# A change to a kernel

A Trainium2 kernel in raw Bass. Each change is traced through the code before it is run; then its result is given, and at the end why.

## The inputs

The reference program's inputs, by name, type and shape:

~~~text
x: float32 [50000, 128]
src: int32 [25000]
dst: int32 [25000]
edge_type_32: int32 [25000]
edge_weight: float32 [25000]
L0_gnn_Wk: float32 [128, 128]
L0_gnn_bk: float32 [128]
L0_gnn_Wq: float32 [128, 128]
L0_gnn_bq: float32 [128]
L0_gnn_Wv: float32 [128, 128]
L0_gnn_bv: float32 [128]
L0_gnn_rel_att: float32 [8, 16]
L0_gnn_rel_msg: float32 [8, 16, 16]
L1_gnn_w_loop: float32 [128, 128]
L1_gnn_w_bases: float32 [8, 128, 128]
L1_gnn_w_rel_coef: float32 [32, 8]
L1_gnn_att_l_w: float32 [1, 128]
L1_gnn_w_bias: float32 [128]
L1_gnn_bn_gamma: float32 [128]
L1_gnn_bn_beta: float32 [128]
~~~

## The kernel

This version passes the check below. Parts that the changes do not touch are left out, as marked.

~~~python
from contextlib import ExitStack, contextmanager
import concourse.bass as bass
from concourse import mybir
ALU = mybir.AluOpType
ACT = mybir.ActivationFunctionType
AX = mybir.AxisListType
F32 = mybir.dt.float32
BF16 = mybir.dt.bfloat16
I32 = mybir.dt.int32
NODES = 50000
EDGES = 25000
D = 128
HEADS = 8
DK = D // HEADS
RELS = 32
BASES = 8
P = 128
T = -(-EDGES // P)
G = 4
NG = T // G
UNROLL = 4
CH = 8
# ... lines 23 to 25 left out
FIX = T + 1
PIECES = [7] * 6 + [4, 2, 1]
NC = len(PIECES)
PIECE_ENDS = [sum(PIECES[:n + 1]) for n in range(NC)]
PIECE_FROM = [0] + PIECE_ENDS[:-1]
PIECE_W = [G * n for n in PIECES]
W = max(PIECE_W)
KV = 4
XS = 3
LEAD = 3
# ... lines 36 to 42 stand in the diff
DRAIN = 4
FILL = 8
SMALL_STEPS = NG + 2
FETCH_AT = NG - 5
ACROSS_AT = NG + 20
TINY = 1e-30
# ... lines 49 to 52 left out
assert PIECE_ENDS[-1] == NG and NG * G == T and NG % UNROLL == 1 and NCH == NG and (NCH - 1) * CHUNK + LASTP * CH == NODES
# ... lines 54 to 59 left out
        self.last = isinstance(i, int) and self.g == NG - 1
        self.np = LASTP if self.last else P
# ... lines 62 to 71 left out
        for _ in range(n):
# ... lines 73 to 98 left out
class LoopChain:
    def __init__(self, eng, sem, per, turn):
        self.eng, self.sem, self.per, self.turn, self.n = eng, sem, per, turn, 0
    def __call__(self, ins, wait=True):
        self.n += 1
        ins.then_inc(self.sem, 1)
        if wait:
            self.wait(self.n)
    def wait(self, n):
        self.eng.wait_ge(self.sem, self.turn * self.per + n)
    def end(self):
        assert self.n == self.per, (self.n, self.per)
def program(nc, x, src, dst, near, rel, ew, wk, wk_t, bk, wq_t, bq, wv, bv, rel_att, rel_msg, w_loop, w_bases,
# ... lines 112 to 117 left out
    def sb(name, shape, dt=F32, c=ctx):
        return c.enter_context(nc.sbuf_tensor(name, shape, dt))
    with ctx:
        rows = sb("rows", [P, T + 2, D])
        ident = sb("ident", [P, P])
        ones_row = sb("ones_row", [1, P])
        ones_col = sb("ones_col", [P, 1])
        carried_by = sb("carried_by", [P, P])
# ... lines 126 to 151 left out
        coef = sb("coef", [P, T, BASES])
# ... lines 153 to 163 left out
        base_att = sb("base_att", [D, BASES])
# ... lines 165 to 168 left out
        logits_fix = sb("logits_fix", [P, BASES])
        dst_logits = sb("dst_logits", [P, T, BASES])
# ... lines 171 to 188 left out
def row_stats_steps(nc, st, part, np, x, n):
    s, p = st[0:np, 0:n, :], part[0:np]
    tt = nc.vector.tensor_tensor
    def rows(a, b):
# ... lines 193 to 205 left out
    (rows, combine, square), finish = row_stats_steps(nc, st, part, np, x, n)
# ... lines 207 to 210 left out
def split3(nc, m, link, out, x, t):
    f, b = t
    n = x.shape[-1]
    f, b, pick = f[:, 0:n], b[:, :, 0:n], m["ident"]
    cp, tt = nc.vector.tensor_copy, nc.vector.tensor_tensor
# ... lines 216 to 223 left out
def setup(nc, m):
    (dst_x, cont, more, pen_cont, pen_more, stops, in_first, in_last, inside, pen_first, pen_last, head_end, valid,
     apart, same, pen_same, ident) = (m[n] for n in (
        "dst_x", "cont", "more", "pen_cont", "pen_more", "stops", "in_first", "in_last", "inside", "pen_first",
        "pen_last", "head_end", "valid", "apart", "same", "pen_same", "ident"))
    gather_idx, scatter_idx, carried_by, rows = m["gather_idx"], m["scatter_idx"], m["carried_by"], m["rows"]
    ends_dram = nc.dram_tensor("ends_dram", [P, 2], F32).ap()
    with ExitStack() as c:
        new_sem = c.enter_context(phase_sems(nc))
        def sb(name, shape, dt=F32):
            return c.enter_context(nc.sbuf_tensor(name, shape, dt))
# ... lines 235 to 256 left out
        ps = c.enter_context(nc.psum_tensor("ps_setup", [P, 3, 512], F32))
        s_zero, s_blocks, s_edges, s_weights = sem("s_zero"), sem("s_blocks"), sem("s_edges"), sem("s_weights")
        s_pool, s_pool_done, s_dve, s_mm = (sem(n) for n in ("s_pool", "s_pool_done", "s_dve", "s_mm"))
# ... lines 260 to 263 left out
        def _(sp):
# ... lines 265 to 291 left out
        def _(act):
# ... lines 293 to 300 left out
        def _(pool):
# ... lines 302 to 312 left out
            nc.gpsimd.memset(ident[:, :], 0.0).then_inc(s_pool, 1)
# ... lines 314 to 319 left out
        def _(dve):
            link = Chain(dve, s_dve)
            ts, tt, cp = nc.vector.tensor_scalar, nc.vector.tensor_tensor, nc.vector.tensor_copy
# ... lines 323 to 329 left out
            cp(ends[:, 1:2], edge_i[:, 1, T - 1:T]).then_inc(s_ends, 1)
# ... lines 331 to 390 left out
            nc.vector.tensor_reduce(m["base_att"][:, :], base_tmp[:, :].rearrange("i (b o) -> i b o", b=BASES),
                                    AX.X, ALU.add)
# ... lines 393 to 398 left out
        def _(pe):
# ... lines 400 to 402 left out
            mm = nc.tensor.matmul
            mm(ps[:, 0, 0:D], m["ones_row"][:, :], att_row[:, :], start=True, stop=True)
            mm(ps[:, 1, 0:D], wv_nat[:, :], msg_blocks[:, :], start=True, stop=True)
            mm(ps[0:3, 2, 0:D], bv_col[:, :].to_broadcast([D, 3]), msg_blocks[:, :], start=True, stop=True)\
                .then_inc(s_mm, 1)
class Count:
# ... lines 409 to 414 left out
    def wait(self, n):
        self.eng.wait_ge(self.sem, n)
def row_at(rows, t):
    return rows[:, 1 + t, :]
def piece_of(g):
    return sum(g >= e for e in PIECE_ENDS)
def plan_sums():
# ... lines 422 to 428 stand in the diff
def plan_dense():
    plan, d = {}, LEAD
    for i in range(NG):
        n = 2 - i % 2 if i < FIRST_STEP else i % 2
        if d < NG and n:
            plan[i] = tuple(range(d, min(d + n, NG)))
            d += n
    assert d >= NG
# ... lines 437 to 444 left out
assert len(TURNED) == len(STEP_AT)
# ... lines 446 to 454 left out
def flow0(nc, m):
    rows, ident, att, coef = m["rows"], m["ident"], m["att"], m["coef"]
    gather_idx, scatter_idx = m["gather_idx"], m["scatter_idx"]
    scale = float(DK) ** -0.5
    with ExitStack() as c:
        new_sem = c.enter_context(phase_sems(nc))
        def sb(name, shape, dt=F32):
            return c.enter_context(nc.sbuf_tensor(f"{name}_f", shape, dt))
        def sem(name):
            return new_sem(f"{name}_f")
        def sems(name, n=2):
            return [sem(f"{name}{k}_") for k in range(n)]
        ends = sb("gathered", [P, 2, 2, G, D])
        ends_t = sb("gathered_t", [P, 2, 2, G * P])
# ... lines 469 to 477 left out
        grown = sb("grown", [P, HEADS, W + 1])
# ... lines 479 to 483 left out
        mine = sb("mine", [P, 2, 2, HEADS + 1])
# ... lines 485 to 497 left out
        tail = sb("tail", [P, D])
        head = sb("head", [P, D])
        ps_t = [c.enter_context(nc.psum_tensor(f"ps_t{b}_f", [P, G * P], F32)) for b in range(2)]
        ps_qkv = c.enter_context(nc.psum_tensor("ps_qkv_f", [P, 10, 2, P], F32))
        ps_s = c.enter_context(nc.psum_tensor("ps_s_f", [P, 512], F32))
# ... lines 503 to 506 left out
        src_in, dst_in, saved = (sems(n) for n in ("src_in", "dst_in", "saved"))
        q_done, q_used = sem("q_done"), sem("q_used")
        kv_done, v_copied, k_used = (sems(n, KV) for n in ("kv_done", "v_copied", "k_used"))
        t_full, t_free = sems("t_full"), sems("t_free")
        x_in, x_out = sems("x_in", XS), sems("x_out", XS)
        x_stats, x_sd_ready, x_scale, x_normed, s_dve, s_att, s_grown, s_exp, s_weights = (sem(n) for n in (
            "x_stats", "x_sd_ready", "x_scale", "x_normed", "dve", "att", "grown", "exp", "weights"))
        xd_in, kept = sems("xd_in", 4), sems("kept", 4)
# ... lines 515 to 517 left out
        s_mine, s_all, s_part, s_part_exp, s_deg, s_tail, s_scaled, s_carried, s_head, s_saved, sent, s_cleared = (
            sem(n) for n in ("mine", "all", "part", "part_exp", "deg", "tail", "scaled", "carried", "head",
# ... lines 520 to 528 left out
        def _(pool):
# ... lines 530 to 566 left out
        def _(sp):
# ... lines 568 to 584 left out
            sp.dma_start(m["sums_table"][:, 0, :], rows[:, 0, :]).then_inc(kept_first, 16)
            def clear(d):
                np = x_part(d)
# ... lines 588 to 613 left out
            sp.dma_start(m["xd_kept"][1][:, T, :], rows[:, FIX, :]).then_inc(s_saved, 16)
# ... lines 615 to 617 left out
        def _(pe):
            mm = nc.tensor.matmul
# ... lines 620 to 714 left out
        def _(act):
# ... lines 716 to 729 left out
            def x_normalise(d, j0, j1):
                s, np = d % XS, x_part(d)
# ... lines 732 to 745 left out
            def deviation(g, n):
                act.wait_ge(stats_ready, g + 1)
                nc.scalar.activation(sd[:, g % 2, 0:n], mv[:, g % 2, 1, 0:n], ACT.Sqrt, bias=m["eps_col"][:, :],
                                     scale=1.0 / D).then_inc(sd_ready, 1)
# ... lines 750 to 775 left out
            for i in range(LAST_TURN + 1):
                k, spread = TURNED.get(i), DENSE_AT.get(i - 1, ())
                turned = k is not None and within(k - 2) is not None
# ... lines 779 to 813 left out
        def _(dve):
            tt, ts, stt, cp = (nc.vector.tensor_tensor, nc.vector.tensor_scalar, nc.vector.scalar_tensor_tensor,
                               nc.vector.tensor_copy)
            scan = nc.vector.tensor_tensor_scan
            mark = Count(dve, s_dve)
            link = lambda ins: mark.wait(mark(ins))
# ... lines 820 to 823 left out
            def x_measure(d):
                s, np = d % XS, x_part(d)
# ... lines 826 to 830 left out
            def x_scales(d):
                e, np = d % XM, x_part(d)
# ... lines 833 to 843 left out
            def scores(i, h):
                s = i % 2
                b, n = (2 * i + h) % KV, (2 * i + h) // KV
                if h == 0:
                    dve.wait_ge(q_used, i + 1)
                dve.wait_ge(v_copied[b], n + 1)
                q = q_sb[:, s, 2 * h:2 * h + 2, :]
                tt(q, q, ps_kv[b][:, :, 0:D], ALU.mult).then_inc(k_used[b], 1)
                dve.wait_ge(k_used[b], n + 1)
                t = G * i + 2 * h
                nc.vector.tensor_reduce(att[:, :, t:t + 2].rearrange("p h j -> p j h"),
                                        q.rearrange("p j (h d) -> p j h d", h=HEADS), AX.X, ALU.add)\
                    .then_inc(s_att, 1)
            def weights_begin(n):
                a, b, s, w = G * PIECE_FROM[n], G * PIECE_ENDS[n], n % 2, PIECE_W[n]
                dve.wait_ge(s_att, 2 * PIECE_ENDS[n])
                for h in range(HEADS):
                    last = scan(tops[:, s, h, 0:w], m["pen_cont"][:, a:b], att[:, h, a:b],
                                0.0 if n == 0 else tops[:, 1 - s, h, PIECE_W[n - 1] - 1:PIECE_W[n - 1]],
                                ALU.add, ALU.max)
                link(last)
                for h in range(HEADS):
                    last = scan(top[:, h, 0:w][:, ::-1], m["pen_more_c"][:, a:b][:, ::-1], tops[:, s, h, 0:w][:, ::-1],
                                0.0, ALU.add, ALU.max)
                link(last)
                tt(grown[:, :, 0:w], att[:, :, a:b], top[:, :, 0:w], ALU.subtract)
                if n == 0:
                    nc.vector.memset(grown[:, :, w], 0.0).then_inc(s_grown, 1)
                else:
                    link(tt(grown[:, :, w], tops[:, 1 - s, :, PIECE_W[n - 1] - 1], top[:, :, 0], ALU.subtract))
                    ts(grown[:, :, w], grown[:, :, w], 0.0, None, ALU.min).then_inc(s_grown, 1)
            def weights_end(n):
                a, b, s, w = G * PIECE_FROM[n], G * PIECE_ENDS[n], n % 2, PIECE_W[n]
                dve.wait_ge(s_exp, n + 1)
                if n > 0:
                    link(tt(kept_part[:, :], grown[:, :, w], totals[:, 1 - s, :, PIECE_W[n - 1] - 1], ALU.mult))
                for h in range(HEADS):
                    last = scan(totals[:, s, h, 0:w], m["cont"][:, a:b], grown[:, h, 0:w],
                                0.0 if n == 0 else kept_part[:, h:h + 1], ALU.mult, ALU.add)
                link(last)
                link(tt(top[:, :, 0:w], totals[:, s, :, 0:w], over_heads(m["stops_c"][:, a:b], HEADS), ALU.mult))
                for h in range(HEADS):
                    last = scan(top[:, h, 0:w][:, ::-1], m["more_c"][:, a:b][:, ::-1], top[:, h, 0:w][:, ::-1], 0.0,
                                ALU.mult, ALU.add)
                link(last)
                link(nc.vector.reciprocal(top[:, :, 0:w], top[:, :, 0:w]))
                if n > 0:
                    tt(handed[:, n, :], kept_part[:, :], top[:, :, 0], ALU.mult)
                tt(att[:, :, a:b], grown[:, :, 0:w], top[:, :, 0:w], ALU.mult).then_inc(s_weights, 1)
                dve.wait_ge(s_weights, n + 1)
                for q, x in enumerate((tops, totals)):
                    link(tt(grown[:, :, 0:w], x[:, s, :, 0:w], over_heads(m["head_end"][:, a:b], HEADS), ALU.mult))
                    link(nc.vector.tensor_reduce(head_parts[:, q, n, :], grown[:, :, 0:w], AX.X, ALU.add))
# ... lines 897 to 908 left out
            def across_begin():
# ... lines 910 to 915 left out
                cp(mine[:, 0, 1, 0:HEADS], tops[:, s, :, PIECE_W[-1] - 1]).then_inc(s_mine, 1)
# ... lines 917 to 919 left out
                tt(part[:, :, :], mine[:, 0, :, 0:HEADS], whole[:, 0, :, 0:HEADS], ALU.subtract).then_inc(s_part, 1)
            def across_end():
# ... lines 922 to 929 left out
                cp(mine[:, 1, 1, HEADS:HEADS + 1], deg[:, T - 1:T]).then_inc(s_mine, 1)
# ... lines 931 to 963 left out
            def sum_step(k):
                t, p, pp = (within(k - n) for n in range(3))
                if t is not None:
                    if t in PIECE_FROM:
                        dve.wait_ge(s_weights, piece_of(t) + 1)
# ... lines 969 to 982 left out
                if pp is not None:
                    mark.wait(scaled)
                    shift_of(pp, G)
                if p is not None:
                    mark.wait(z_done)
                    parts, finish = row_stats_steps(nc, st[:, p % 2, :, :], mv[:, p % 2, :, :], P, z[:, p % 4, :, :], G)
                for j in range(G):
                    if t is not None:
                        if j == 0:
                            mark.wait(weighed)
                        else:
                            dve.wait_ge(summed, G * t + j)
                        stt(row_at(rows, G * t + j), before, m["cont"][:, G * t + j:G * t + j + 1],
                            row_at(rows, G * t + j), ALU.mult, ALU.add).then_inc(summed, 1)
# ... lines 997 to 999 left out
                    elif p is not None:
                        mark.wait(step_done)
# ... lines 1002 to 1010 left out
                if p is not None:
                    mark.wait(step_done)
# ... lines 1013 to 1017 left out
            for i in range(LAST_TURN):
# ... lines 1019 to 1036 left out
                if STEP_AT.get(i) == NG - 1:
                    dve.wait_ge(summed, G * NG)
                    cp(tail[:, :], rows[:, T, :]).then_inc(s_tail, 1)
                    dve.wait_ge(s_tail, 1)
                    tt(of_heads(tail[:, :]), of_heads(tail[:, :]),
                       part[:, 1, :].unsqueeze(2).to_broadcast([P, HEADS, DK]), ALU.mult).then_inc(s_scaled, 1)
# ... lines 1043 to 1045 left out
            dve.wait_ge(s_carried, 1)
            link(tt(rows[:, FIX, :], ps_qkv[:, 0, 0, :], head[:, :], ALU.add))
            mark.wait(residual(NG, rows[:, FIX:FIX + 1, :], 1))
            row_stats(nc, link, st[:, NG % 2, :, :], mv[:, NG % 2, :, :], P, z[:, NG % 4, :, :], 1)\
                .then_inc(stats_ready, 1)
            mark.wait(scale_of(NG, 1))
            shift_of(NG, 1)
            dve.wait_ge(small_full, SMALL_STEPS + 1)
            ts(m["logits_fix"][:, :], ps_s[:, 0:BASES], m["valid"][:, T:T + 1], None, ALU.mult)
def flow1(nc, m):
    rows, ident, coef = m["rows"], m["ident"], m["coef"]
    gather_idx, scatter_idx, dst_logits = m["gather_idx"], m["scatter_idx"], m["dst_logits"]
    score, weight = m["att"][:, 0, :], m["att"][:, 1, :]
    with ExitStack() as c:
        new_sem = c.enter_context(phase_sems(nc))
        def sb(name, shape, dt=F32):
            return c.enter_context(nc.sbuf_tensor(f"{name}_g", shape, dt))
        def sem(name):
            return new_sem(f"{name}_g")
        def sems(name, n=2):
            return [sem(f"{name}{k}_") for k in range(n)]
        def ps(name, shape):
# ... lines 1068 to 1074 stand in the diff
        odd = sb("odd", [P, 2, D])
        tops = sb("tops", [P, 2, W])
        top = sb("top", [P, W])
        grown = sb("grown", [P, W + 1])
        totals = sb("totals", [P, 2, W])
        kept_part = sb("kept_part", [P, 1])
        handed = sb("handed", [P, NC])
        head_parts = sb("head_parts", [P, 2, NC])
        mine = sb("mine", [P, 2, 2])
        whole = sb("whole", [P, 2, 2])
        own = sb("own", [P, 2])
        part = sb("part", [P, 2])
        tmp = sb("tmp", [P, 2 * P])
        tail = sb("tail", [P, D])
        head = sb("head", [P, D])
        xd = sb("xd", [P, 4, G, D])
# ... lines 1091 to 1106 stand in the diff
            "bases", "by_turned", "by_sb", "l_carried", "dve", "ones", "summed", "grown", "exp", "weights"))
        s_mine, s_all, s_part, s_part_exp, s_scaled, s_carried, s_head, s_fix, s_stats, sent = (sem(n) for n in (
# ... lines 1109 to 1114 stand in the diff
            return LASTP if d == NG - 1 else P
        def turns_of(k, n=2):
            return len(range(k, NG, n))
        @block.gpsimd
        def _(pool):
            def scatter(col):
                nc.gpsimd.indirect_dma_start(
                    out=m["delta_table"][:, :],
                    out_offset=bass.IndirectOffsetOnAxis(ap=scatter_idx[:, col:col + 1], axis=0),
                    in_=rows[:, 1 + col, :], in_offset=None, bounds_check=NODES - 1, oob_is_err=False,
# ... lines 1125 to 1130 left out
            for i in range(NG):
                if i >= 4:
                    pool.wait_ge(turned[i % 2], i // 2 - 1)
                for j in range(G):
# ... lines 1135 to 1137 left out
                    ).then_inc(fetched[i % 4], 16)
# ... lines 1139 to 1143 left out
            nc.gpsimd.indirect_dma_start(
                out=head[:, :], out_offset=None, in_=m["sums_table"].rearrange("p t d -> (p t) d"),
                in_offset=bass.IndirectOffsetOnAxis(ap=m["head_idx"][:, 0:1], axis=0),
            ).then_inc(s_head, 16)
            pool.wait_ge(s_fix, 1)
# ... lines 1149 to 1151 left out
        def _(sp):
            def load_x(d):
                if d >= 2:
                    sp.wait_ge(grammed[d % 2], d // 2)
                sp.dma_start(xg[0:x_part(d), d % 2, :, 0:D], m["x1_table"][d * CHUNK:d * CHUNK + x_part(d) * CH, :]
                             .rearrange("(p j) d -> p j d", j=CH)).then_inc(x_in[d % 2], 16)
            def load_end(g):
                if g >= 4:
                    sp.wait_ge(used[g % 4], g // 4)
                sp.dma_start(xd[:, g % 4, :, :], m["xd_kept"][1][:, G * g:G * g + G, :]).then_inc(xd_in[g % 4], 16)
# ... lines 1162 to 1168 stand in the diff
                    load_x(i)
                for g in SUMS_AT.get(i, ()):
                    load_end(g)
                for g in SUMS_AT.get(i - 2, ()):
                    keep(g)
            sp.wait_ge(used[fix4], NG // 4)
            sp.dma_start(xd[:, fix4, 0, :], m["xd_kept"][1][:, T, :]).then_inc(xd_in[fix4], 16)
        @block.tensor
        def _(pe):
            mm = nc.tensor.matmul
            def turn_rows(i):
                pe.wait_ge(fetched[i % 4], 64 * (i // 4 + 1))
                if i > 0:
                    pe.wait_ge(turned_sb[(i - 1) % 2], (i - 1) // 2 + 1)
# ... lines 1183 to 1203 stand in the diff
                s, np = i % 2, x_part(i)
# ... lines 1205 to 1211 stand in the diff
                s4 = g % 4
                pe.wait_ge(xd_in[s4], 16 * (g // 4 + 1))
                pe.wait_ge(masked[s4], g // 4 + 1)
                for j in range(n):
                    add(ps_xd, xd[:, s4, j, :], delta[:, s4, j, 0:D])
# ... lines 1217 to 1251 stand in the diff
            gather_parts(1)
# ... lines 1253 to 1259 stand in the diff
        def _(act):
# ... lines 1261 to 1275 stand in the diff
                if j == 0:
                    if g >= 4:
                        act.wait_ge(used[s4], g // 4)
                    act.wait_ge(summed, G * (g + 1))
                nc.scalar.activation(delta[:, s4, j, 0:D], rows[:, 1 + t, :], ACT.Copy, scale=m["valid"][:, t:t + 1])
                if j == G - 1:
                    nc.scalar.activation(delta[:, s4, :, D], m["valid"][:, G * g:G * g + G], ACT.Copy)\
# ... lines 1283 to 1288 stand in the diff
                share = len(work) // G
                for j in range(G):
# ... lines 1291 to 1305 stand in the diff
                mask(g, k)
        @block.vector
        def _(dve):
            tt, ts, stt, cp = (nc.vector.tensor_tensor, nc.vector.tensor_scalar, nc.vector.scalar_tensor_tensor,
                               nc.vector.tensor_copy)
            scan = nc.vector.tensor_tensor_scan
            mark = Count(dve, s_dve)
# ... lines 1313 to 1326 stand in the diff
                link(last)
            def weights_begin(n):
                a, b, s, w = G * PIECE_FROM[n], G * PIECE_ENDS[n], n % 2, PIECE_W[n]
                for k in range(2):
                    dve.wait_ge(score_done[k], len(range(k, PIECE_ENDS[n], 2)))
                link(ts(weight[:, a:b], score[:, a:b], SLOPE, None, ALU.mult))
                link(tt(score[:, a:b], score[:, a:b], weight[:, a:b], ALU.max))
                link(scan(tops[:, s, 0:w], m["pen_cont"][:, a:b], score[:, a:b],
                          0.0 if n == 0 else tops[:, 1 - s, PIECE_W[n - 1] - 1:PIECE_W[n - 1]], ALU.add, ALU.max))
                link(scan(top[:, 0:w][:, ::-1], m["pen_more_c"][:, a:b][:, ::-1], tops[:, s, 0:w][:, ::-1], 0.0,
                          ALU.add, ALU.max))
                tt(grown[:, 0:w], score[:, a:b], top[:, 0:w], ALU.subtract)
                if n == 0:
                    nc.vector.memset(grown[:, w:w + 1], 0.0).then_inc(s_grown, 1)
                else:
                    link(tt(grown[:, w:w + 1], tops[:, 1 - s, PIECE_W[n - 1] - 1:PIECE_W[n - 1]], top[:, 0:1],
                            ALU.subtract))
                    ts(grown[:, w:w + 1], grown[:, w:w + 1], 0.0, None, ALU.min).then_inc(s_grown, 1)
            def weights_end(n):
                a, b, s, w = G * PIECE_FROM[n], G * PIECE_ENDS[n], n % 2, PIECE_W[n]
                dve.wait_ge(s_exp, n + 1)
                if n > 0:
                    link(tt(kept_part[:, :], grown[:, w:w + 1], totals[:, 1 - s, PIECE_W[n - 1] - 1:PIECE_W[n - 1]],
                            ALU.mult))
                link(scan(totals[:, s, 0:w], m["cont"][:, a:b], grown[:, 0:w], 0.0 if n == 0 else kept_part[:, 0:1],
                          ALU.mult, ALU.add))
                link(tt(top[:, 0:w], totals[:, s, 0:w], m["stops_c"][:, a:b], ALU.mult))
                link(scan(top[:, 0:w][:, ::-1], m["more_c"][:, a:b][:, ::-1], top[:, 0:w][:, ::-1], 0.0,
                          ALU.mult, ALU.add))
                link(nc.vector.reciprocal(top[:, 0:w], top[:, 0:w]))
                if n > 0:
                    stt(handed[:, n:n + 1], top[:, 0:1], kept_part[:, 0:1], m["cont"][:, a:a + 1], ALU.mult, ALU.mult)
                link(tt(weight[:, a:b], grown[:, 0:w], top[:, 0:w], ALU.mult))
                tt(weight[:, a:b], weight[:, a:b], m["norm"][:, a:b], ALU.mult).then_inc(s_weights, 1)
                dve.wait_ge(s_weights, n + 1)
                for q, x in enumerate((tops, totals)):
                    link(tt(grown[:, 0:w], x[:, s, 0:w], m["head_end"][:, a:b], ALU.mult))
                    link(nc.vector.tensor_reduce(head_parts[:, q, n:n + 1], grown[:, 0:w], AX.X, ALU.add))
            def boundary(n, masks, op, combine):
# ... lines 1366 to 1372 stand in the diff
                s, w = (NC - 1) % 2, PIECE_W[-1]
                link(nc.vector.tensor_reduce(own[:, :], head_parts[:, :, :], AX.X, ALU.add))
                ts(mine[:, 0, 0:1], own[:, 0:1], m["pen_headed"][:, 0:1], None, ALU.add)
                cp(mine[:, 0, 1:2], tops[:, s, w - 1:w]).then_inc(s_mine, 1)
                boundary(0, m["pen_same"], ALU.max, ALU.add)
                tt(part[:, :], mine[:, 0, :], whole[:, 0, :], ALU.subtract).then_inc(s_part, 1)
            def across_end():
                s, w = (NC - 1) % 2, PIECE_W[-1]
# ... lines 1381 to 1383 left out
                ts(mine[:, 1, 0:1], own[:, 0:1], m["apart"][:, 0:1], None, ALU.mult)
                cp(mine[:, 1, 1:2], own[:, 1:2]).then_inc(s_mine, 1)
# ... lines 1386 to 1389 left out
            def weigh(g):
                for k in range(2):
                    dve.wait_ge(row_done[k], (G // 2) * (g + 1))
                mine_ = turn_of(g)
                return mark(tt(mine_, mine_, weight[:, G * g:G * g + G].unsqueeze(2).to_broadcast([P, G, D]), ALU.mult))
            def chain(g, j, weighed):
# ... lines 1396 to 1398 left out
                if j == 0:
                    mark.wait(weighed)
                n = PIECE_FROM.index(g) if j == 0 and g in PIECE_FROM else 0
                by = handed[:, n:n + 1] if n > 0 else m["cont"][:, t:t + 1]
                stt(rows[:, 1 + t, :], rows[:, t, :], by, rows[:, 1 + t, :], ALU.mult, ALU.add).then_inc(summed, 1)
# ... lines 1404 to 1425 stand in the diff
                        join(i - 1, G - 1)
# ... lines 1427 to 1463 stand in the diff
                weighed = weigh(g)
                for j in range(G):
                    chain(g, j, weighed)
            across_end()
            dve.wait_ge(summed, T)
            ts(tail[:, :], rows[:, T, :], part[:, 1:2], None, ALU.mult).then_inc(s_scaled, 1)
# ... lines 1470 to 1476 stand in the diff
            ts(delta[:, fix4, 0, 0:D], rows[:, FIX, :], m["valid"][:, T:T + 1], None, ALU.mult)\
                .then_inc(masked[fix4], 1)
            dve.wait_ge(s_stats, 1)
            cp(m["gram_sb"][:, :], ps_g[:, 0:D + 1])
            cp(m["xd_sb"][:, :], ps_xd)
            cp(m["dd_sb"][:, :], ps_dd)
def centre(nc, m):
    with ExitStack() as c:
        new_sem = c.enter_context(phase_sems(nc))
        def sb(name, shape, dt=F32):
            return c.enter_context(nc.sbuf_tensor(f"{name}_c", shape, dt))
# ... lines 1488 to 1503 left out
        s_dve, s_mean, s_row, s_row_sb, s_outer, s_cov, s_cw, s_cw_sb, s_var = (sem(n) for n in (
# ... lines 1505 to 1507 left out
        def _(dve):
            link = Chain(dve, s_dve)
            ts, tt, stt = nc.vector.tensor_scalar, nc.vector.tensor_tensor, nc.vector.scalar_tensor_tensor
# ... lines 1511 to 1533 left out
        def _(pe):
            mm = nc.tensor.matmul
            pe.wait_ge(s_mean, 1)
            nc.tensor.transpose(ps_rows[0:1, 0:D], mean_x[:, :], m["ident"][:, :])
# ... lines 1538 to 1542 left out
            mm(ps_outer[:, 1, 0:D], x_row[:, :], d_row[0:1, :], start=True, stop=True).then_inc(s_outer, 1)
            pe.wait_ge(s_cov, 1)
            mm(ps_cw[:, 0:D], cov[:, :], m["wloop_sb"][:, :], start=True, stop=True).then_inc(s_cw, 1)
# ... lines 1546 to 1548 left out
def output(nc, m):
    rows, ident = m["rows"], m["ident"]
    with ExitStack() as c:
        new_sem = c.enter_context(phase_sems(nc))
        def sb(name, shape, dt=F32):
            return c.enter_context(nc.sbuf_tensor(f"{name}_o", shape, dt))
        def sems(name, n=2):
            return [new_sem(f"{name}_o{k}") for k in range(n)]
        def ps(name, shape):
            return c.enter_context(nc.psum_tensor(f"{name}_o", shape, F32))
# ... lines 1559 to 1575 left out
        ps_t = ps("ps_t", [P, 2, G * P])
        ps_u = ps("ps_u", [P, 2, CH, D])
        ps_a = ps("ps_a", [P, 512])
        turned, turned_sb, lin = (sems(n) for n in ("turned", "turned_sb", "lin"))
        x_in, x_used, d_in, d_scaled, zed, sd_ready, scale_ready, normed, x_out = (
            sems(n, 4) for n in ("x_in", "x_used", "d_in", "d_scaled", "zed", "sd_ready", "scale_ready",
                                 "normed", "x_out"))
        s_add, s_relu, s_stat, s_rows, s_sqrt, s_sqrt_done, s_a, s_bc, s_ready, s_tail = (
            sems(n, 1)[0] for n in ("add", "relu", "stat", "rows", "sqrt", "sqrt_done", "a", "bc", "ready", "tail"))
# ... lines 1585 to 1587 left out
        def _(sp):
# ... lines 1589 to 1599 left out
        def _(pe):
            mm = nc.tensor.matmul
            def turn_rows(t):
                s, u, s4, u4 = t.slot(), t.uses(), t.slot(4), t.uses(4)
                pe.wait_ge(x_in[s4], 16 * (u4 + 1))
                for h in range(2):
                    pe.wait_ge(turned_sb[h], t.g)
                    for j in range(G):
                        last = nc.tensor.transpose(ps_t[:, h, j * P:(j + 1) * P], x1[:, s4, h * G + j, :], ident[:, :])
                    last.then_inc(turned[h], 1)
            def body(t):
# ... lines 1611 to 1615 left out
                for h in range(2):
                    pe.wait_ge(turned_sb[h], t.g + 1)
                    mm(ps_u[:, s, h * G:(h + 1) * G, :], m["ones3"][:, :],
                       base_parts[:, :].unsqueeze(1).to_broadcast([3, G, D]), start=True, stop=False,
                       skip_group_check=True)
# ... lines 1621 to 1625 left out
            mm(ps_a[:, 0:D], m["ones_row"][:, :], a_row[0:1, :], start=True, stop=True).then_inc(s_bc, 1)
# ... lines 1627 to 1630 left out
        def _(act):
            def turned_out(t):
                s, u = t.slot(), t.uses()
                act.wait_ge(lin[s], u)
                for h in range(2):
                    act.wait_ge(turned[h], t.g + 1)
                    nc.scalar.activation(x1_t[:, s, h * G * P:(h + 1) * G * P], ps_t[:, h, :], ACT.Copy)\
                        .then_inc(turned_sb[h], 1)
            def deviation(t):
                s4, u4 = t.slot(4), t.uses(4)
                act.wait_ge(zed[s4], u4 + 1)
                nc.scalar.activation(sd[:, s4, :], mv[:, s4, 1, :], ACT.Sqrt, bias=m["eps_col"][:, :],
                                     scale=1.0 / D).then_inc(sd_ready[s4], 1)
            def normalise(t, j0, j1):
# ... lines 1645 to 1651 left out
                if j1 == CH:
                    last.then_inc(normed[s4], 1)
                    act.wait_ge(normed[s4], u4 + 1)
                    act.dma_start(m["out"][ds(t.g * CHUNK, t.np * CH), :].rearrange("(p j) d -> p j d", j=CH),
                                  y[0:t.np, s4, :, :]).then_inc(x_out[s4], 16)
# ... lines 1657 to 1674 left out
        def _(dve):
            link = Chain(dve, s_rows)
            ts, tt, stt = nc.vector.tensor_scalar, nc.vector.tensor_tensor, nc.vector.scalar_tensor_tensor
# ... lines 1678 to 1688 left out
            def step(t, p):
                halves = [slice(h * G, (h + 1) * G) for h in range(2)]
                if p:
# ... lines 1692 to 1694 left out
                    stat.wait(1)
                    parts, finish = row_stats_steps(nc, st[:, q4, :, :], mv[:, q4, :, :], P, z[:, q4, :, :], CH)
                if t:
# ... lines 1698 to 1702 left out
                    add(tt(z[:, s4, halves[0], :], ps_u[:, s, halves[0], :], delta[:, s4, halves[0], :], ALU.add),
                        wait=False)
                if p:
                    stat(parts[1](), wait=not t)
                if t:
                    add(tt(z[:, s4, halves[1], :], ps_u[:, s, halves[1], :], delta[:, s4, halves[1], :], ALU.add),
                        wait=False)
                if p:
                    stat.wait(2)
                    stat(parts[2](), wait=not t)
                if t:
                    add.wait(1)
                    stt(z[:, s4, halves[0], :], z[:, s4, halves[0], :], 0.0, x1[:, s4, halves[0], :], ALU.max, ALU.add)\
                        .then_inc(s_relu, 1)
                if p:
                    stat.wait(3)
                    finish().then_inc(zed[q4], 1)
                if t:
                    add.wait(2)
                    stt(z[:, s4, halves[1], :], z[:, s4, halves[1], :], 0.0, x1[:, s4, halves[1], :], ALU.max, ALU.add)\
                        .then_inc(x_used[s4], 1)
                    first, _ = row_stats_steps(nc, st[:, s4, :, :], mv[:, s4, :, :], P, z[:, s4, :, :], CH)
# ... lines 1725 to 1740 left out
        def _(pool):
            def scale(t):
# ... lines 1743 to 1776 left out
~~~

## The check

Each version is built for the chip and then run in the instruction-level simulator with its race detector on. The run must end, and the outputs must be finite and agree with the reference within bounds. A version can fail by a data race, a semaphore race, a deadlock, NaN or inf, wrong values, a read of memory that it has not written, or a refusal by the build. The simulator fills memory that was never written with NaN and refuses most reads of bytes that still belong to an earlier tile. The race detector takes semaphore waits and drains, with what follows from them, as order. Queue order serves between TensorE's matmuls and transposes, except in the row-tile case below; on another engine it does not order a compute instruction's write after an earlier compute instruction's read, whatever the distance. It also counts as data races, when nothing orders them, two engines on one PSUM bank and 32-partition quadrant, reads included; two matmuls from different row tiles of one tiling mode into one bank and quadrant; and two Pool instructions in which different Q7 cores both read or both write the same 16 partitions, the cores being counted from each operand's start partition. A wait on an engine's compute instruction covers its earlier compute instructions. Most reads of SBUF or PSUM bytes last written under another tensor's name are refused, padding included.

## Change 1, to the kernel above

~~~diff
--- before.py
+++ after.py
@@ -36,7 +36,7 @@
 XM = 4
 CLEAR_FROM = 20
 FIRST_STEP = 24
-OPENING = 3
+CARRIED = 2
 BEHIND = 5
 STEP_EVERY = 2
 EARLY_STEPS = (NG - FIRST_STEP) // STEP_EVERY + 1
@@ -422,7 +422,7 @@
     plan, g = {}, 0
     for i in range(NG + 1):
         most = 1 if i < PIECE_ENDS[-4] else 2 if i < NG else NG
-        ready = [k for k in range(g, NG) if PIECE_ENDS[piece_of(k)] <= i][:most]
+        ready = [k for k in range(g, NG) if PIECE_ENDS[piece_of(k)] < i or i == NG][:most]
         if ready:
             plan[i], g = tuple(ready), ready[-1] + 1
     return plan
@@ -1068,7 +1068,7 @@
             return c.enter_context(nc.psum_tensor(f"{name}_g", shape, F32))
         ends = sb("gathered", [P, 4, G, D])
         ends_t = sb("gathered_t", [P, 2, G * P])
-        bases_sb = sb("bases_sb", [D, BASES * D])
+        bases_sb = sb("bases_sb", [D, BASES * D + BASES])
         by_t = sb("carried_by_t", [P, P])
         sel = sb("sel", [P, 2, G, BASES])
         even = sb("even", [P, 2, D])
@@ -1091,16 +1091,14 @@
         delta = sb("delta", [P, 4, G, D + 1])
         xg = sb("xg", [P, 2, CH, D + 1])
         ps_t = ps("ps_t", [P, G * P])
-        ps_p = ps("ps_p", [P, 2, 2, BASES // 2, D])
-        ps_s = ps("ps_s", [P, 512])
-        ps_g = ps("ps_g", [P, 512])
+        ps_p = ps("ps_p", [P, 2, 3, 512])
         ps_x = ps("ps_x", [P, 512])
-        ps_xd, ps_dd = ps_x[:, 0:D], ps_x[:, D:2 * D + 1]
-        fetched, turned, turned_sb, scored, score_done, begun, row_done = (
-            sems("fetched", 4), *(sems(n) for n in ("turned", "turned_sb", "scored", "score_done", "begun",
-                                                    "row_done")))
-        based = [sems(f"based{h}_") for h in range(2)]
-        p_free = [sems(f"p_free{h}_") for h in range(2)]
+        ps_xd, ps_dd, ps_g = ps_x[:, 0:D], ps_x[:, D:2 * D + 1], ps_x[:, 2 * D + 1:3 * D + 2]
+        ps_o = ps_p[:, 1, 2, :]
+        fetched, turned, turned_sb, score_done, begun, row_done = (
+            sems("fetched", 4), *(sems(n) for n in ("turned", "turned_sb", "score_done", "begun", "row_done")))
+        based = [sems(f"based{h}_") for h in range(3)]
+        p_free = [sems(f"p_free{h}_") for h in range(3)]
         x_in, grammed = sems("x_in"), sems("grammed")
         xd_in, used, masked, kept = (sems(n, 4) for n in ("xd_in", "used", "masked", "kept"))
         s_bases, by_turned, by_sb, l_carried, s_dve, s_ones, summed, s_grown, s_exp, s_weights = (sem(n) for n in (
@@ -1109,6 +1107,9 @@
             "mine", "all", "part", "part_exp", "scaled", "carried", "head", "fix", "stats", "sent"))
         block = c.enter_context(nc.Block())
         fix4 = NG % 4
+        part_of = [0, 3 * D, 6 * D, BASES * D + BASES]
+        def product(j, b):
+            return ps_p[:, j % 2, b // 3, b % 3 * D:(b % 3 + 1) * D]
         def turn_of(g):
             return rows[:, 1 + G * g:1 + G * g + G, :]
         def x_part(d):
@@ -1162,7 +1163,7 @@
             def keep(g):
                 sp.wait_ge(summed, G * (g + 1))
                 sp.dma_start(m["sums_table"][:, 1 + G * g:1 + G * g + G, :], turn_of(g)).then_inc(kept[g % 4], 16)
-            sp.dma_start(bases_sb[:, :].rearrange("i (b o) -> i b o", b=BASES),
+            sp.dma_start(bases_sb[:, 0:BASES * D].rearrange("i (b o) -> i b o", b=BASES),
                          m["w_bases"].rearrange("b i o -> i b o")).then_inc(s_bases, 16)
             for i in range(NG + 3):
                 if i < NG:
@@ -1183,21 +1184,18 @@
                 for j in range(G):
                     last = nc.tensor.transpose(ps_t[:, j * P:(j + 1) * P], ends[:, i % 4, j, :], ident[:, :])
                 last.then_inc(turned[i % 2], 1)
-            def scores(i):
-                pe.wait_ge(turned_sb[i % 2], i // 2 + 1)
-                if i > 0:
-                    pe.wait_ge(score_done[(i - 1) % 2], (i - 1) // 2 + 1)
-                for j in range(G):
-                    last = mm(ps_s[:, j * BASES:(j + 1) * BASES], ends_t[:, i % 2, j * P:(j + 1) * P],
-                              m["base_att"][:, :], start=True, stop=True)
-                last.then_inc(scored[i % 2], 1)
             def by_bases(i, j):
                 n = i * (G // 2) + j // 2
-                for half in range(2):
+                if j == 0:
+                    pe.wait_ge(turned_sb[i % 2], i // 2 + 1)
+                for k in range(3):
                     if n > 0:
-                        pe.wait_ge(p_free[half][j % 2], n)
-                    mm(ps_p[:, j % 2, half, :, :], ends_t[:, i % 2, j * P:(j + 1) * P],
-                       bases_sb[:, half * 512:(half + 1) * 512], start=True, stop=True).then_inc(based[half][j % 2], 1)
+                        pe.wait_ge(p_free[k][j % 2], n)
+                    elif j == 1 and k == 2:
+                        pe.wait_ge(s_dve, CARRIED)
+                    a, b = part_of[k], part_of[k + 1]
+                    mm(ps_p[:, j % 2, k, 0:b - a], ends_t[:, i % 2, j * P:(j + 1) * P], bases_sb[:, a:b],
+                       start=True, stop=True).then_inc(based[k][j % 2], 1)
             def add(out, lhs_t, rhs):
                 return mm(out, lhs_t, rhs, start=False, stop=False, skip_group_check=True)
             def gram(i, j):
@@ -1205,7 +1203,7 @@
                 if j == 0:
                     pe.wait_ge(x_in[s], 16 * (i // 2 + 1))
                 for k in (2 * j, 2 * j + 1):
-                    last = add(ps_g[:, 0:D + 1], xg[0:np, s, k, 0:D], xg[0:np, s, k, :])
+                    last = add(ps_g, xg[0:np, s, k, 0:D], xg[0:np, s, k, :])
                 if j == G - 1:
                     last.then_inc(grammed[s], 1)
             def products(g, n=G):
@@ -1217,35 +1215,34 @@
                     last = add(ps_dd, delta[:, s4, j, 0:D], delta[:, s4, j, :])
                 last.then_inc(used[s4], 1)
             def zeros(start):
-                for out in (ps_g[:, 0:D + 1], ps_x[:, 0:2 * D + 1]):
-                    last = mm(out, ident[:, :], rows[:, 0, 0:1].to_broadcast([P, out.shape[-1]]), start=start,
-                              stop=not start, skip_group_check=True)
-                return last
+                out = ps_x[:, 0:3 * D + 2]
+                return mm(out, ident[:, :], rows[:, 0, 0:1].to_broadcast([P, 3 * D + 2]), start=start,
+                          stop=not start, skip_group_check=True)
             def gather_parts(n):
                 pe.wait_ge(s_mine, n + 1)
                 for q in range(2):
-                    last = nc.tensor.transpose(ps_s[:, q * P:(q + 1) * P], mine[:, n, q:q + 1].to_broadcast([P, P]),
+                    last = nc.tensor.transpose(ps_t[:, q * P:(q + 1) * P], mine[:, n, q:q + 1].to_broadcast([P, P]),
                                                ident[:, :])
                 last.then_inc(s_all, 1)
-            nc.tensor.transpose(ps_s[:, 2 * P:3 * P], m["carried_by"][:, :], ident[:, :]).then_inc(by_turned, 1)
+            nc.tensor.transpose(ps_o[:, 0:P], m["carried_by"][:, :], ident[:, :]).then_inc(by_turned, 1)
             zeros(True)
+            pe.wait_ge(by_sb, 1)
+            mm(ps_o[:, P:P + BASES], by_t[:, :], m["logits_fix"][:, :], start=True, stop=True)\
+                .then_inc(l_carried, 1)
+            pe.wait_ge(s_ones, 1)
+            for j in range(G):
+                gram(0, j)
             turn_rows(0)
-            pe.wait_ge(by_sb, 1)
-            mm(ps_s[:, 3 * P:3 * P + BASES], by_t[:, :], m["logits_fix"][:, :], start=True, stop=True)\
-                .then_inc(l_carried, 1)
             pe.wait_ge(s_bases, 16)
-            pe.wait_ge(s_ones, 1)
             for i in range(NG):
-                if i == 0:
-                    pe.wait_ge(s_dve, OPENING)
-                scores(i)
                 for g in SUMS_AT.get(i - 2, ()):
                     products(g)
                 for j in range(G):
                     if j == G // 2 and i + 1 < NG:
                         turn_rows(i + 1)
                     by_bases(i, j)
-                    gram(i, j)
+                    if i > 0:
+                        gram(i, j)
             for g in SUMS_AT.get(NG - 2, ()):
                 products(g)
             gather_parts(0)
@@ -1253,7 +1250,7 @@
             for g in SUMS_AT.get(NG - 1, ()) + SUMS_AT.get(NG, ()):
                 products(g)
             pe.wait_ge(s_scaled, 1)
-            mm(ps_s[:, 3 * P:4 * P], m["carried_by"][:, :], tail[:, :], start=True, stop=True).then_inc(s_carried, 1)
+            mm(ps_t[:, 3 * P:4 * P], m["carried_by"][:, :], tail[:, :], start=True, stop=True).then_inc(s_carried, 1)
             products(NG, 1)
             zeros(False).then_inc(s_stats, 1)
         @block.scalar
@@ -1261,15 +1258,15 @@
             def turned_out(i):
                 act.wait_ge(turned[i % 2], i // 2 + 1)
                 if i >= 2:
-                    act.wait_ge(based[1][1], (i - 1) * (G // 2))
+                    act.wait_ge(based[2][1], (i - 1) * (G // 2))
                 nc.scalar.activation(ends_t[:, i % 2, :], ps_t[:, :], ACT.Copy).then_inc(turned_sb[i % 2], 1)
             def begin(i, j):
                 n, t = i * (G // 2) + j // 2, G * i + j
                 act.wait_ge(based[0][j % 2], n + 1)
                 if n > 0:
                     act.wait_ge(row_done[j % 2], n)
-                nc.scalar.activation(even[:, j % 2, :], ps_p[:, j % 2, 0, 0, :], ACT.Copy, scale=coef[:, t, 0:1])
-                nc.scalar.activation(odd[:, j % 2, :], ps_p[:, j % 2, 0, 1, :], ACT.Copy, scale=coef[:, t, 1:2])\
+                nc.scalar.activation(even[:, j % 2, :], product(j, 0), ACT.Copy, scale=coef[:, t, 0:1])
+                nc.scalar.activation(odd[:, j % 2, :], product(j, 1), ACT.Copy, scale=coef[:, t, 1:2])\
                     .then_inc(begun[j % 2], 1)
             def mask(g, j):
                 s4, t = g % 4, G * g + j
@@ -1283,6 +1280,10 @@
                         .then_inc(masked[s4], 1)
             def masks(i):
                 return [(g, j) for g in SUMS_AT.get(i, ()) for j in range(G)]
+            def grown_exp(n):
+                act.wait_ge(s_grown, n + 1)
+                nc.scalar.activation(grown[:, 0:PIECE_W[n] + 1], grown[:, 0:PIECE_W[n] + 1], ACT.Exp)\
+                    .then_inc(s_exp, 1)
             turned_out(0)
             for i in range(NG):
                 work = masks(i - 1)
@@ -1291,15 +1292,13 @@
                     if j == G // 2 and i + 1 < NG:
                         turned_out(i + 1)
                     begin(i, j)
-                    if j == G - 1 and i + 1 in PIECE_ENDS:
-                        n = PIECE_ENDS.index(i + 1)
-                        act.wait_ge(s_grown, n + 1)
-                        nc.scalar.activation(grown[:, 0:PIECE_W[n] + 1], grown[:, 0:PIECE_W[n] + 1], ACT.Exp)\
-                            .then_inc(s_exp, 1)
+                    if j == 2 and i in PIECE_ENDS:
+                        grown_exp(PIECE_ENDS.index(i))
                     for g, k in work[share * j:share * (j + 1)]:
                         mask(g, k)
             for g, k in masks(NG - 1):
                 mask(g, k)
+            grown_exp(NC - 1)
             act.wait_ge(s_part, 1)
             nc.scalar.activation(part[:, :], part[:, :], ACT.Exp).then_inc(s_part_exp, 1)
             for g, k in masks(NG):
@@ -1313,14 +1312,15 @@
             link = lambda ins: mark.wait(mark(ins))
             def opening():
                 dve.wait_ge(by_turned, 1)
-                cp(by_t[:, :], ps_s[:, 2 * P:3 * P]).then_inc(by_sb, 1)
+                cp(by_t[:, :], ps_o[:, 0:P]).then_inc(by_sb, 1)
                 fix = m["logits_fix"]
                 for b in range(BASES):
                     last = stt(dst_logits[:, :, b], m["head_end"][:, :], fix[:, b:b + 1], dst_logits[:, :, b],
                                ALU.mult, ALU.add)
                 link(last)
                 dve.wait_ge(l_carried, 1)
-                link(tt(dst_logits[:, T - 1, :], dst_logits[:, T - 1, :], ps_s[:, 3 * P:3 * P + BASES], ALU.add))
+                link(tt(dst_logits[:, T - 1, :], dst_logits[:, T - 1, :], ps_o[:, P:P + BASES], ALU.add))
+                assert mark.n == CARRIED
                 for b in range(BASES):
                     backwards = dst_logits[:, ::-1, b]
                     last = scan(backwards, m["more"][:, ::-1], backwards, 0.0, ALU.mult, ALU.add)
@@ -1366,7 +1366,7 @@
                 dve.wait_ge(s_all, n + 1)
                 for q in range(2):
                     link(tt(tmp[:, :].rearrange("p (c k) -> p c k", c=2),
-                            ps_s[:, 0:2 * P].rearrange("p (c k) -> p c k", c=2),
+                            ps_t[:, 0:2 * P].rearrange("p (c k) -> p c k", c=2),
                             masks[q][:, :].rearrange("p (k c) -> p c k", c=2), combine))
                     link(nc.vector.tensor_reduce(whole[:, n, q:q + 1], tmp[:, :], AX.X, op))
             def across():
@@ -1404,22 +1404,31 @@
             def add(i, j, b):
                 t = G * i + j
                 out = (even, odd)[b % 2][:, j % 2, :]
-                return stt(out, ps_p[:, j % 2, b // 4, b % 4, :], coef[:, t, b:b + 1], out, ALU.mult, ALU.add)
+                return stt(out, product(j, b), coef[:, t, b:b + 1], out, ALU.mult, ALU.add)
             def join(i, j):
-                dve.wait_ge(p_free[1][j % 2], i * (G // 2) + j // 2 + 1)
+                dve.wait_ge(p_free[2][j % 2], i * (G // 2) + j // 2 + 1)
                 tt(rows[:, 1 + G * i + j, :], even[:, j % 2, :], odd[:, j % 2, :], ALU.add).then_inc(row_done[j % 2], 1)
+            def pick(i):
+                s = i % 2
+                mark.wait(logits_at[i])
+                return mark(tt(sel[:, s, :, :], sel[:, s, :, :], coef[:, G * i:G * i + G, :], ALU.mult))
+            def score_of(i, picked):
+                mark.wait(picked)
+                nc.vector.tensor_reduce(score[:, G * i:G * i + G], sel[:, i % 2, :, :], AX.X, ALU.add)\
+                    .then_inc(score_done[i % 2], 1)
             def body(i):
                 s = i % 2
-                if i in PIECE_ENDS:
-                    weights_end(PIECE_ENDS.index(i))
+                if i - 1 in PIECE_ENDS:
+                    weights_end(PIECE_ENDS.index(i - 1))
                 work = [(g, j) for g in SUMS_AT.get(i, ()) for j in range(G)]
                 share = len(work) // G
                 weighed = {}
                 for j in range(G):
-                    n = i * (G // 2) + j // 2
+                    n, t = i * (G // 2) + j // 2, G * i + j
                     dve.wait_ge(begun[j % 2], n + 1)
-                    two = mark(add(i, j, 2))
-                    add(i, j, 3).then_inc(p_free[0][j % 2], 1)
+                    add(i, j, 2).then_inc(p_free[0][j % 2], 1)
+                    dve.wait_ge(based[1][j % 2], n + 1)
+                    three = mark(add(i, j, 3))
                     if j > 0:
                         join(i, j - 1)
                     elif i > 0:
@@ -1427,37 +1436,36 @@
                     if j == 0:
                         for g in SUMS_AT.get(i, ()):
                             weighed[g] = weigh(g)
-                    dve.wait_ge(based[1][j % 2], n + 1)
-                    mark.wait(two)
+                    dve.wait_ge(p_free[0][j % 2], n + 1)
                     four = mark(add(i, j, 4))
-                    dve.wait_ge(p_free[0][j % 2], n + 1)
-                    five = mark(add(i, j, 5))
-                    if j == 0:
-                        dve.wait_ge(scored[s], i // 2 + 1)
-                        both = mark(tt(sel[:, s, :, :], ps_s[:, 0:G * BASES].rearrange("p (j b) -> p j b", j=G),
-                                       dst_logits[:, G * i:G * i + G, :], ALU.add))
-                    if j == 1:
-                        mark.wait(both)
-                        picked = mark(tt(sel[:, s, :, :], sel[:, s, :, :], coef[:, G * i:G * i + G, :], ALU.mult))
+                    mark.wait(three)
+                    add(i, j, 5).then_inc(p_free[1][j % 2], 1)
+                    if j == 0 and i > 0:
+                        picked = pick(i - 1)
                     for g, k in work[share * j:share * (j + 1)]:
                         chain(g, k, weighed[g])
+                    dve.wait_ge(based[2][j % 2], n + 1)
                     mark.wait(four)
                     mark(add(i, j, 6))
-                    mark.wait(five)
-                    add(i, j, 7).then_inc(p_free[1][j % 2], 1)
-                    if j == 1:
-                        mark.wait(picked)
-                        nc.vector.tensor_reduce(score[:, G * i:G * i + G], sel[:, s, :, :], AX.X, ALU.add)\
-                            .then_inc(score_done[s], 1)
-                    if j == 2 and i + 1 in PIECE_ENDS:
-                        weights_begin(PIECE_ENDS.index(i + 1))
+                    logits_at[i] = mark(tt(sel[:, s, j, :], ps_p[:, j % 2, 2, 2 * D:2 * D + BASES], dst_logits[:, t, :],
+                                           ALU.add))
+                    dve.wait_ge(p_free[1][j % 2], n + 1)
+                    add(i, j, 7).then_inc(p_free[2][j % 2], 1)
+                    if j == 0 and i > 0:
+                        score_of(i - 1, picked)
+                    if j == 1 and i in PIECE_ENDS:
+                        weights_begin(PIECE_ENDS.index(i))
+            logits_at = {}
+            cp(bases_sb[:, BASES * D:BASES * D + BASES], m["base_att"][:, :])
             nc.vector.memset(xg[:, 0, :, D:D + 1], 1.0)
             nc.vector.memset(xg[:, 1, :, D:D + 1], 1.0).then_inc(s_ones, 1)
             opening()
-            assert mark.n == OPENING
             for i in range(NG):
                 body(i)
             join(NG - 1, G - 1)
+            weights_end(NC - 2)
+            score_of(NG - 1, pick(NG - 1))
+            weights_begin(NC - 1)
             weights_end(NC - 1)
             across()
             for g in SUMS_AT.get(NG, ()):
@@ -1470,7 +1478,7 @@
             dve.wait_ge(s_head, 16)
             link(ts(head[:, :], head[:, :], part[:, 0:1], None, ALU.mult))
             dve.wait_ge(s_carried, 1)
-            tt(rows[:, FIX, :], ps_s[:, 3 * P:4 * P], head[:, :], ALU.add).then_inc(s_fix, 1)
+            tt(rows[:, FIX, :], ps_t[:, 3 * P:4 * P], head[:, :], ALU.add).then_inc(s_fix, 1)
             dve.wait_ge(used[fix4], NG // 4)
             dve.wait_ge(s_fix, 1)
             cp(delta[:, fix4, 0, D:D + 1], m["valid"][:, T:T + 1])
~~~

### Trace

**1. Hunks, in order.**
- Constants: `OPENING = 3` becomes `CARRIED = 2`.
- `plan_sums`: ready test becomes `< i or i == NG`, moving SUMS_AT (DVE chains, ACT masks, PE products, SP loads).
- `bases_sb` grows by 8 columns (32 B per partition).
- PSUM: `ps_p` becomes [P,2,3,512]; `ps_s` and the old `ps_g` go; `ps_g` moves into `ps_x`; `ps_o` is `ps_p[:,1,2,:]`. `scored` goes; `based` and `p_free` become three pairs.
- `part_of` and `product` are new; the `bases_sb` DMA fills columns 0:1024.
- PE: `scores` goes, `by_bases` has three parts, `gram(0,·)` moves ahead, `zeros` is one matmul, boundary work moves to `ps_t`.
- ACT: `turned_out` waits `based[2][1]`, `grown_exp` comes one group later.
- DVE: logits, `pick`/`score_of`, and `weights_begin`/`weights_end` shift.

**2. PSUM size and columns.** `ps_t` has 512 fp32 (one bank), `ps_p` six banks, `ps_x` one: 8 of 8. Parts are 384, 384 and 264 columns, each under 512. Product 7 lies at bank 2, 128:256, and logits at 256:264, matching `2 * D:2 * D + BASES`. `ps_g` is `ps_x[:,257:386]`, 129 columns. All fits.

**3. Shared accumulation bank.** Does gram clear the product sums? `zeros(True)` starts once over 0:386, and every `add` has `start=False`. By the Trainium skill's PSUM page, the one start clears the bank's bits, the written columns get theirs set, and later adds accumulate. The last gram has K=106, still a 128-row tile, so no different row tiles meet. DVE reads only after `s_stats`. Closed.

**4. Extra weight columns.** Who writes `bases_sb[:,1024:1032]`? DVE's `cp(..., m["base_att"])`, ahead of the memset that raises `s_ones`. PE waits `s_ones` 1 before the loop, which covers the earlier cp, and `s_bases` 16 covers the DMA. `base_att` comes from setup. Closed.

**5. Opening in bank (1,2).** PE transposes into `ps_o[:,0:128]`. DVE waits `by_turned` and copies; PE waits `by_sb` before writing 128:136. DVE waits `l_carried` and adds. Marks: `link(last)` is 1, the tt is 2, so the assert holds. The following scans make 3, which agrees with the old OPENING. `by_bases(0,1)` at k=2 waits `s_dve` 2 before overwriting; j=0 uses the other half, and j=3 has n=1 and waits `p_free[2][1]`. PE needs nothing from DVE beyond `by_sb`, `s_ones` and `s_dve` 2, and DVE needs only PE steps already issued. No cycle.

**6. Gram moved.** `gram(0,0..3)` waits `x_in[0]` 16 and raises `grammed[0]` to 1; `load_x(2)` waits exactly that. The loop skips i=0, so counts are kept.

**7. Product banks.** Bank part 0 holds b=0,1,2. ACT reads 0 and 1 and raises `begun`; DVE waits `begun` before add 2, which raises `p_free[0]`. ACT and DVE never share the bank at once, and the PE wait covers both. Part 1: add 3 after `based[1]`, then 4, then 5 with `p_free[1]`. Part 2: after `based[2]`, add 6, logits, add 7 with `p_free[2]`. For i=0, j=2, n=1: PE waits 1 on each `p_free[k][0]`, reached at j=0. At i=48, j=3, n=97, the wait is 97, given by j=1.

**8. even/odd dependencies.** Chain 2→4: wait `p_free[0] n+1`. 3→5: `mark.wait(three)`. 4→6: `mark.wait(four)`. 5→7: `p_free[1] n+1`. `join` waits `p_free[2] n+1`, which also covers add 6. ACT overwrites after `row_done[j % 2]` n. Closed.

**9. sel and scores.** The logits tt takes one PSUM input, which is legal. `pick(i-1)` waits the j=3 mark of i-1 and so covers j=0..2. Could slot s be rewritten while `score_of(i-2)` still reads it? That reduce runs in body(i-1) at j=0; at j=1 DVE waits `mark.wait(three)` on a later DVE instruction, which covers the reduce. Closed. The final `score_of(NG-1, pick(NG-1))` supplies score 48.

**10. ends_t reuse.** `based[2][1]` gets two increments per i, at j=1 and j=3. `turned_out(i)` waits 2(i-1), met when i-2 is wholly multiplied. Closed.

**11. Sum plan.** PIECE_ENDS = 7,14,21,28,35,42,46,48,49. New plan: i=8→0, …, 41→33, 42→34, 43→35,36, 44→37,38, 45→39,40, 46→41, 47→42,43, 48→44,45, 49→46,47,48. Piece 0 begins in body(7) at j=1 and ends at the start of body(8), before `weigh(0)`. Piece 6 ends in body(47) before 42. Pieces 7 and 8 end before the group at 49. No weight is used early.

**12. grown and exp.** At i=7, ACT does `turned_out(8)`, `begin(7,2)`, then waits `s_grown` 1, raised by DVE at j=1. DVE reached j=1 using `begin(7,1)` only. `score_done` for 0..6 is 4 and 3, complete at j=0. Order at the end: begin(7) in body 48, end(7) after the loop, begin(8), end(8). The single `grown` never holds two pieces. ACT gives exp 8 at i=48 and exp 9 after the masks.

**13. Tail deadlock.** ACT masks(48) are groups 44,45, needing `used` from 40 (PE i=47) and 41 (PE i=48): met before `gather_parts(0)`. ACT then gives exp 9 and the part exp. DVE chains 46..48 on itself and enters `across_end`, raising `s_mine` 2. Does mask(48) stall that? It needs `used[0]` 12 from products(44), placed after `gather_parts(1)`; that waits only on DVE, whose printed chain lines do not need masks. PE then does products(44), which frees mask(48) and SP's `load_end(48)`; products(48) follows. SP keeps finish at i=51, and `s_head` is awaited only after `across_end`. `used[1]` reaches 12 with group 45, which `fix4` = 1 needs. The interior of `chain` and `across_end` is partly left out, so the count there rests on printed lines.

**14. ps_t at the end.** Does `gather_parts(0)` overwrite what ACT reads? `by_bases(48,0)` waited `turned_sb[0]` 25, the last read. `gather_parts(1)` waits `s_mine` 2, after `boundary(0)`'s reads; the carried matmul waits `s_scaled`, after `boundary(1)`. DVE reads 384:512 after `s_carried`. Closed.

**15. Weighing.** No fault was found. The riskiest access is the first product written over `ps_o` in bank (1,2), closed by `pe.wait_ge(s_dve, CARRIED)` with two marks; next comes mask(48) against products(44), closed in step 13. The remaining risk sits in omitted lines. The forecast is a pass.

Verdict before the run: it passes the check (chance of passing: 87 in 100).

### Result

The version passed the check. It also gave the right result on a Trainium2 chip.

## Why change 1 passed

A near version deadlocked:

~~~text
DeadlockException: Deadlock detected!
simulate(): machine quiescent with 26 timeline(s) still parked — deadlock:
  core 0 I-13222: parked on SemWait { wait: SyncWait { sync_type: semaphore, id: 152, ant_name: Some("summed_g"), wait_mode: sem_ge_imm, wait_value: Some(188), wait_reg: None }, receive_overhead_ns: 8 }
  core 0 I-13547: parked on SemWait { wait: SyncWait { sync_type: semaphore, id: 134, ant_name: Some("used0__g"), wait_mode: sem_ge_imm, wait_value: Some(12), wait_reg: None }, receive_overhead_ns: 0 }
[cut]
~~~

From that version to this one:

~~~diff
--- before.py
+++ after.py
@@ -1464,4 +1464,5 @@
                 body(i)
             join(NG - 1, G - 1)
+            weights_end(NC - 2)
             score_of(NG - 1, pick(NG - 1))
             weights_begin(NC - 1)
~~~

The easiest place to break is the end of the loop. `body(i)` now closes a piece only when `i - 1 in PIECE_ENDS`. PIECE_ENDS is 7, 14, 21, 28, 35, 42, 46, 48, 49, so pieces 0 to 6 close inside bodies, the last in `body(47)`. Piece 7 would need `body(49)`, which does not exist, and piece 8 closes after the loop. The line `weights_end(NC - 2)` supplies piece 7.

Without it `s_weights` gets 7 increments in the loop and one from `weights_end(NC - 1)`, 8 in all. That same call then executes `dve.wait_ge(s_weights, n + 1)` with 9, and DVE stops for ever. `s_exp` is not the block: ACT still issues nine exps. DVE never reaches `across()` or the chains of groups 46 to 48, so `summed` stays at 4·46 = 184. The message's wait for 188 is group 46's.

PE stops in `gather_parts(0)`, before `products(44)`, so `used[0]` stays at 11. The wait for 12 is likely SP's `load_end(48)`. The owner of the 188 wait is not named; it is likely Pool's scatter, whose wait is left out. The shown part of the message does not print the DVE wait; the deciding rule, that each awaited count must be produced, follows from the code.

The trace in hindsight. The forecast was right. Steps 11 and 12 decided it: they place end(7) "after the loop", before begin(8), with end(8) following. 

Step 12 counted the exps and the order on `grown` but did not count `s_weights`, which reaches 9 only because of that call; the near run shows this count was the real hazard. Step 13 correctly traced `used[0]` 12 to `products(44)`, the wait seen in the near run. It rested partly on left-out lines inside `chain` and `across_end`; the pass settles, for the simulator, that no deadlock hides there. The chip run gave the right result too.

To carry over. When a per-piece call in an unrolled loop moves one turn later, list every piece whose trigger now falls past the last turn, and recount the semaphore that call increments against its own `n + 1` wait.
